# A change to a kernel

A Trainium2 kernel in raw Bass. Each change is traced through the code before it is run; then its result is given, and at the end why.

## The inputs

From the reference program:

~~~python
kernel_name = 'mk_adaln_d2_jaxref_r4_6ee579'
~~~

The reference program's inputs, by name, type and shape:

~~~text
L0_attn_x: float32 [4, 1024, 256]
L0_attn_wq: float32 [256, 256]
L0_attn_wk: float32 [256, 256]
L0_attn_wv: float32 [256, 256]
L0_ffn_w_gate: float32 [704, 256]
L0_ffn_w_up: float32 [704, 256]
L0_ffn_w_down: float32 [256, 704]
L0_c: float32 [4, 256]
L0_wmod: float32 [256, 1536]
L1_attn_W_attn: float32 [512, 256]
L1_attn_alpha: float32 []
L1_attn_beta: float32 []
L1_attn_gamma: float32 []
L1_ffn_ln1_g: float32 [256]
L1_ffn_ln1_b: float32 [256]
L1_ffn_ln2_g: float32 [256]
L1_ffn_ln2_b: float32 [256]
L1_ffn_Wq: float32 [256, 256]
L1_ffn_bq: float32 [256]
L1_ffn_Wk: float32 [256, 256]
L1_ffn_bk: float32 [256]
L1_ffn_Wv: float32 [256, 256]
L1_ffn_bv: float32 [256]
L1_ffn_Wp: float32 [256, 256]
L1_ffn_bp: float32 [256]
L1_ffn_gate_W: float32 [256, 8]
L1_ffn_gate_b: float32 [8]
L1_ffn_exp_W1: float32 [8, 256, 1024]
L1_ffn_exp_b1: float32 [8, 1024]
L1_ffn_exp_W2: float32 [8, 1024, 256]
L1_ffn_exp_b2: float32 [8, 256]
L1_c: float32 [4, 256]
L1_wmod: float32 [256, 1536]
~~~

## The kernel

This version passes the check below. Parts that the changes do not touch are left out, as marked.

~~~python
from contextlib import ExitStack
import concourse.bass as bass
from concourse import mybir
F32 = mybir.dt.float32
BF16 = mybir.dt.bfloat16
I32 = mybir.dt.int32
U32 = mybir.dt.uint32
ALU = mybir.AluOpType
ACT = mybir.ActivationFunctionType
AX = mybir.AxisListType
P = 128
B, T, D = 4, 1024, 256
# ... lines 13 to 69 left out
class Side:
    def __init__(self, eng, full, free, banks, per_batch, batch):
        self.eng, self.full, self.free, self.banks = eng, full, free, banks
# ... lines 73 to 75 left out
    def wait_free(self):
        if self.n >= len(self.banks):
            self.eng.wait_ge(self.free, self.batch * self.per_batch + (self.n + 1 - len(self.banks)))
    def wait_full(self):
        self.eng.wait_ge(self.full, self.batch * self.per_batch + (self.n + 1))
# ... lines 81 to 83 left out
def build(nc, A, out):
    ctx = ExitStack()
    with ctx:
        def sb(name, shape, dt=F32):
            return ctx.enter_context(nc.sbuf_tensor(name, shape, dt))
        def sem(name):
            return ctx.enter_context(nc.semaphore(name))
# ... lines 91 to 219 left out
        bpart = parts[0:BR, 0, :, 0:P]
        bias_d = nc.dram_tensor("bias_d", [NPART, BR, P], BF16).ap()
        mod_d = nc.dram_tensor("mod_d", [B, 2 * MODS * D], F32).ap()
        parts_d = nc.dram_tensor("parts_d", [2, D, NPART, T], BF16).ap()
        mrow_d = nc.dram_tensor("mrow_d", [NPART, UNITS, P], BF16).ap()
        base_d = nc.dram_tensor("base_d", [B, T, D], F32).ap()
        flat_d = nc.dram_tensor("flat_d", [B, T, D], F32).ap()
        xs_d = nc.dram_tensor("xs_d", [SLOTS, D], F32).ap()
        ys_d = nc.dram_tensor("ys_d", [SLOTS, D], F32).ap()
        s_w = sem("weights_in")
        s_const = sem("constants_made")
        s_wld = sem("ffn_weight_in")
        s_wq = sem("ffn_weight_quantised")
        s_wt = sem("ffn_weight_turned")
        s_wc = sem("ffn_weight_copied")
        s_cs = sem("silu_c_made")
# ... lines 236 to 242 stand in the diff
        s_mv = sem("moments_made")
        s_rstd = sem("rstd_made")
        s_h = sem("tokens_made")
        v_full, v_free = sem("v_slot_full"), sem("v_slot_free")
        a_full, a_free = sem("a_slot_full"), sem("a_slot_free")
        o_full, o_free = sem("o_slot_full"), sem("o_slot_free")
        s_scores = sem("scores_ready")
        s_bias = sem("exp_bias_ready")
        s_exp = sem("exp_done")
        s_masked = sem("exp_masked")
        s_silu = sem("silu_done")
        s_hid = sem("hidden_made")
        s_split = sem("q_k_rounded")
        s_parts = sem("parts_made")
        s_pout = [sem("parts0_stored"), sem("parts1_stored")]
        s_stack = [sem(f"stack{n}_in") for n in range(NSTACK)]
# ... lines 259 to 277 left out
        s_counts = sem("counts_made")
        s_route = sem("route_made")
        s_wdiff = sem("logits_subtracted")
        s_wexpd = sem("logits_exponent")
        s_fl = [sem("flat0_in"), sem("flat1_in")]
        s_sent = [sem("rows0_sent"), sem("rows1_sent")]
        s_xg = [sem("x0_in"), sem("x1_in")]
        s_tx, s_xTc = sem("x_turned"), sem("x_copied")
        s_mid, s_gelu = sem("mid_summed"), sem("gelu_done")
        s_tm, s_midT = sem("mid_turned"), sem("mid_copied")
        s_y2, s_yo = sem("expert_out_summed"), sem("expert_out_copied")
        s_ys = [sem("y0_stored"), sem("y1_stored")]
        s_got = [sem(f"rows_got{k}") for k in range(CB_SLOTS)]
        s_rest = [sem(f"rest_in{k}") for k in range(CB_SLOTS)]
        s_cmb = sem("rows_combined")
# ... lines 293 to 299 stand in the diff
        A_L0 = 4 + 8 + sum(-(-(j + 1) // 4) for j in range(TT)) + 4 + 2 * TT
        A_PB = A_L0 + 4 + 8 + 4 + 8 + 4 + 4
        O_PB = 2 * TT + TT + TT + 1
        H_PB = 6
        LN_PB = 6
        STACK_IN = 2 * (1 + len(PAIRS)) * 16
# ... lines 306 to 317 stand in the diff
                sp.wait_ge(s_cmb, t + 1)
                sp.dma_start(out[t // TT, t % TT * P:(t % TT + 1) * P], cmb[:, 2, t % CB_SLOTS])\
                  .then_inc(s_fin[t % CB_SLOTS], 16)
            for name, dst in (("wq", w0[:, 0]), ("wk", w0[:, 1]), ("wv", w0[:, 2]), ("wa", wa[:]),
                              ("Wq", w1[:, 0]), ("Wk", w1[:, 1]), ("Wv", w1[:, 2]), ("Wp", w1[:, 3]),
                              ("gate_W", gate_w[:])):
                sp.dma_start(dst, A[name].rearrange("(c p) n -> p c n", p=P)).then_inc(s_w, 16)
            for i, name in enumerate(("ln1_g", "ln1_b", "ln2_g", "ln2_b", "bv", "bp")):
                sp.dma_start(rows[:, i, :], A[name].partition_broadcast(P)).then_inc(s_w, 16)
            sp.dma_start(gate_b[:], A["gate_b"].partition_broadcast(P)).then_inc(s_w, 16)
            for i, name in enumerate(("bq", "bk")):
                sp.dma_start(bqk[:, i, :], A[name].rearrange("(c p) -> p c", p=P),
                             allow_slow_non_contiguous=True).then_inc(s_w, 16)
            for i, name in enumerate(("alpha", "beta", "gamma")):
                sp.dma_start(abg[:, i:i + 1], A[name].partition_broadcast(P)).then_inc(s_w, 16)
# ... lines 333 to 340 left out
                if m:
                    sp.wait_ge(s_wq, m)
                sp.dma_start(raw_weight(t1, m), A[name].rearrange("(g p) n -> p g n", p=WP if m < 2 else P))\
                  .then_inc(s_wld, 16)
            sp.wait_ge(s_modw, 1)
            sp.dma_start(mod_d, mod[0:B].rearrange("b l m d -> b (l m d)")).then_inc(s_mods, 16)
            sp.wait_ge(s_bsplit, 1)
            sp.dma_start(bias_d.rearrange("n r p -> r n p"), bpart).then_inc(s_bst, 16)
            sp.wait_ge(s_bst, 16)
            sp.wait_ge(s_mods, 16)
            sp.wait_ge(s_wc, 3)
            sp.wait_ge(s_const, 1)
            sp.dma_start(xs_d.rearrange("(t p) d -> p t d", p=P),
                         zero[:].unsqueeze(1).broadcast_to([P, TILES, D])).then_inc(s_zeros, 16)
            with sp.Fori(0, B) as b:
# ... lines 356 to 363 stand in the diff
                        sp.wait_ge(s_parts, i * 8 + (n + 1))
                        sp.dma_start(parts_d[k, m * P:(m + 1) * P, :, half * BANK:(half + 1) * BANK], parts[:, n % 2]).then_inc(s_pout[n % 2], 16)
                        if n % 4 == 3:
                            for p in s_pout:
                                sp.wait_ge(p, i * 64 + 32 * (n // 4 + 1))
                            for g in ((0,), range(1, NSTACK))[n // 4]:
                                stack(i, g)
                    for g in range(GROUPS):
                        maxima(i, g)
                        if g >= 1 and g - 1 + NSTACK < GROUPS:
                            sp.wait_ge(s_av, i * (GROUPS * PIECES) + g * PIECES)
                            stack(i, g - 1 + NSTACK)
                def stack(i, g):
                    w = HG * HD
                    for k, dst in ((0, qs[g % NSTACK]), (1, ks[g % NSTACK])):
                        src = parts_d[k, g * w:(g + 1) * w]
                        sp.dma_start(dst[0:NPART * HD], src.rearrange("(g d) n t -> (d n) g t", d=HD))\
                          .then_inc(s_stack[g % NSTACK], 16)
                        for r, pair in enumerate(PAIRS):
                            sp.dma_start(dst[(NPART + r) * HD:(NPART + r + 1) * HD],
                                         src[:, part_at(k, pair[k])].rearrange("(g d) t -> d g t", d=HD))\
                              .then_inc(s_stack[g % NSTACK], 16)
                def maxima(i, g):
                    sp.wait_ge(s_mrow, i * GROUPS + (g + 1))
                    if g:
                        sp.wait_ge(s_min, i * (16 * GROUPS) + 16 * g)
                    sp.dma_start(mrow_d.rearrange("n u q -> u n q"), mrow[:]).then_inc(s_mst, 16)
                    sp.wait_ge(s_mst, i * (16 * GROUPS) + 16 * (g + 1))
# ... lines 392 to 408 stand in the diff
                    sp.wait_ge(s_sent[c % 2], 32 * TT * (c // 2))
                sp.dma_start(fl[:, c % 2], flat_d[c].rearrange("(t p) d -> p t d", p=P)).then_inc(s_fl[c % 2], 16)
                if c == 1:
                    sp.dma_start(b1s[:].rearrange("n e h -> n (e h)"),
                                 bias_d.rearrange("n r p -> n (r p)")[:, 0:NE * HID]).then_inc(s_wexp, 16)
                    sp.dma_start(b2s[:].rearrange("n e h -> n (e h)"),
                                 bias_d.rearrange("n r p -> n (r p)")[:, NE * HID:]).then_inc(s_wexp, 16)
                    sp.dma_start(gb4[:], mod_d[:, (MODS + GB) * D:(MODS + GB + 1) * D].partition_broadcast(P))\
                      .then_inc(s_wexp, 16)
                    for e in range(NE):
                        sp.dma_start(W1s[:, e], A["W1"][e].rearrange("(c p) n -> p c n", p=P)).then_inc(s_wexp, 16)
                        sp.dma_start(W2s[:, e], A["W2"][e].rearrange("(c p) n -> p c n", p=P)).then_inc(s_wexp, 16)
            for p in s_sent:
                sp.wait_ge(p, 32 * TT * (B // 2))
            def x_in(j, half, k):
# ... lines 424 to 456 left out
        def _(pool):
# ... lines 458 to 474 left out
                               pattern=[[1, P]], channel_multiplier=-1)
            pool.affine_select(out=downto[:], in_=downto[:], compare_op=ALU.is_ge, fill=0.0, base=0,
                               pattern=[[-1, P]], channel_multiplier=1)
            for g in range(2):
                pool.memset(vg[:, g, :, :, HD:HD + 1], 1.0)
            pool.affine_select(out=mask_q[:], in_=mask_q[:], compare_op=ALU.is_ge, fill=NEG, base=0,
                               pattern=[[-1, P]], channel_multiplier=1)
            pool.affine_select(out=mask_k[:], in_=mask_k[:], compare_op=ALU.is_ge, fill=NEG, base=0,
                               pattern=[[1, P]], channel_multiplier=-1)
            pool.drain().then_inc(s_const, 1)
            def roots(b, n):
                pool.wait_ge(s_mv, b * LN_PB + (n + 1))
                pool.tensor_tensor(rstd[:], mv[:, :, 1], eps[:], ALU.add)
                pool.drain()
                pool.tensor_tensor(rstd[:], rstd[:], mhalf[:], ALU.pow)
# ... lines 490 to 505 stand in the diff
                            pool.wait_ge(s_av, i * (GROUPS * PIECES) + (g - 1) * PIECES)
                        w = HG * HD
                        for t in range(TT):
                            pool.tensor_tensor(vg[:, g % 2, t, :, 0:HD],
# ... lines 510 to 515 stand in the diff
                                       ALU.add)
                    pool.drain()
                pool.drain().then_inc(s_prefix, 1)
                for k in ks:
# ... lines 520 to 534 stand in the diff
            pool.memset(ones3[:], 1.0)
            pool.drain().then_inc(s_mconst, 1)
            pool.wait_ge(s_route, 1)
            pool.wait_ge(s_zeros, 16)
            for c in range(B):
                pool.wait_ge(s_fl[c % 2], 16 * (c // 2 + 1))
                for t in range(TT):
                    for n in range(2):
                        tile = c * TT + t
                        pool.indirect_dma_start(
                            xs_d, bass.IndirectOffsetOnAxis(ap=slot_i[:, n, tile:tile + 1], axis=0),
                            fl[:, c % 2, t], None).then_inc(s_sent[c % 2], 16)
            for t in range(NTT):
                k, r = t % CB_SLOTS, t // CB_SLOTS
                if r:
                    pool.wait_ge(s_cmb, t - CB_SLOTS + 1)
# ... lines 551 to 558 left out
        def _(act):
# ... lines 560 to 563 left out
                if m < 2:
                    for c in range(KC):
                        act.copy(wgu[:, m, c, 0:5 * WP], ps[:, 2 * c, 0:5 * WP])
                        act.copy(wgu[:, m, c, 5 * WP:], ps[:, 2 * c + 1, 0:(WG - 5) * WP])
                else:
                    for c in range(IC):
                        act.copy(wdn[0:IW[c], c], ps[0:IW[c], c // 2, c % 2 * D:c % 2 * D + D])
                act.drain().then_inc(s_wc, 1)
            with act.Fori(0, B) as b:
                a = Side(act, a_full, a_free, A_BANKS, A_PB, b)
                vs = Side(act, v_full, v_free, V_BANKS, V_PB, b)
                hs = Side(act, h_full, h_free, H_BANKS, HS_PB, b)
                def turned(dst):
                    for c in range(KC):
                        for half in range(T // BANK):
                            a.wait_full()
# ... lines 580 to 586 stand in the diff
                    act.wait_ge(s_bias, b * TT + (j + 1))
                    act.activation(E[:, j % 2], bank2(V_BANKS[j % 2]), ACT.Exp, bias=nb[:, j:j + 1], scale=SCALE0,
                                   accum_out=rsum[:, j:j + 1]).then_inc(s_exp, 1)
                exp(0)
                for j in range(TT):
                    if j + 1 < TT:
                        exp(j + 1)
                    for i0 in range(0, j + 1, 4):
                        k = min(4, j + 1 - i0)
                        a.wait_full()
# ... lines 597 to 603 stand in the diff
                    vs.wait_full()
                    act.activation(t1[:, t % 2 * INNER:(t % 2 + 1) * INNER], bank2(vs.bank())[:, 0:INNER], ACT.Silu)\
                       .then_inc(s_silu, 1)
                    vs.next(2)
                    hdT = (kT_flat, qT_flat)[t % 2][:, 0:IC * P].rearrange("p (c t) -> p c t", t=P)
                    a.wait_full()
                    act.copy(hdT[:, 0:4], ps[:, a.bank()].rearrange("p (i j) -> p i j", j=P)).then_inc(a_free, 1)
                    a.next()
                    a.wait_full()
# ... lines 613 to 621 stand in the diff
                        if n >= 2:
                            act.wait_ge(s_pout[n % 2], i * 64 + 16 * (n // 2))
                            act.wait_ge(s_parts, i * 8 + (n - 1))
                        add = bqk[:, k, m:m + 1] if biased else 0.0
                        a.wait_full()
                        act.activation(qf[:, n % 2], ps[:, a.bank()], ACT.Identity, bias=add)
                        act.activation(parts[:, n % 2, part_at(k, 0)], ps[:, a.bank()], ACT.Identity, bias=add)
                        act.drain().then_inc(s_split, 1)
                        act.sem_inc(a_free, 1)
                        a.next()
                    for n in range(GROUPS * len(STEPS) + 1):
                        if n < GROUPS * len(STEPS):
                            qc, kt = STEPS[n % len(STEPS)]
                            off = max(0, kt * P - qc * BANK)
                            for piece in range(n * HG, (n + 1) * HG):
                                hs.wait_full()
                                if piece >= ER:
                                    act.wait_ge(s_av, i * (GROUPS * PIECES) + (piece - ER + 1))
                                act.activation(er[:, piece % ER, off:], ps[:, hs.bank(), off:], ACT.Exp, scale=SCALE1)\
                                   .then_inc(h_free, 1)
                                hs.next()
                        if n and (n - 1) % len(STEPS) in LAST_STEP:
                            g, qc = (n - 1) // len(STEPS), STEPS[(n - 1) % len(STEPS)][0]
                            act.wait_ge(s_av, i * (GROUPS * PIECES) + n * HG)
                            if g or qc:
                                before = ("products", g - (qc == 0), (qc - 1) % CHUNKS)
# ... lines 648 to 661 stand in the diff
                act.wait_ge(s_tx, j + 1)
                act.copy(xgT[:, k], ps[:, 4 + k, 0:D]).then_inc(s_xTc, 1)
            def gelu(j, k, early=False):
                act.wait_ge(s_mid, j + 1)
                if not early:
                    act.wait_ge(s_tm, j - 1)
                act.activation(mid[:, k], bank2(0), ACT.Gelu).then_inc(s_gelu, 1)
            act.wait_ge(s_sent[0], 32 * TT * (B // 2))
            act.wait_ge(s_sent[1], 32 * TT * (B // 2))
            x_copy(0, 0)
            act.preload_act_table(ACT.Gelu)
            gelu(0, 0, early=True)
            x_copy(1, 1)
            gelu(1, 1, early=True)
            with act.Fori(1, TILES // 2) as half:
                for k in range(2):
# ... lines 678 to 681 left out
        def _(dve):
# ... lines 683 to 743 left out
            with dve.Fori(0, B) as b:
# ... lines 745 to 750 left out
                    dve.drain()
                    for t in range(TT):
                        dve.bn_aggr(mv[:, t], st[:, t])
                    dve.drain().then_inc(s_mv, 1)
                    dve.wait_ge(s_rstd, b * LN_PB + (n + 1))
                    for t in range(TT):
                        dve.tensor_scalar(dst[:, t], src[:, t], mv[:, t, 0:1], rstd[:, t:t + 1],
                                          ALU.subtract, ALU.mult)
                    dve.drain()
                def affine(dst, src, scale, shift):
                    dve.tensor_tensor(dst, src, scale.unsqueeze(1).broadcast_to(tiles), ALU.mult)
                    dve.drain()
                    dve.tensor_tensor(dst, dst, shift.unsqueeze(1).broadcast_to(tiles), ALU.add)
                    dve.drain()
                dve.wait_ge(s_x, (b + 1) * 32)
# ... lines 766 to 772 stand in the diff
                       .then_inc(v_free, 1)
                    vs.next()
                def bias(j):
                    dve.wait_ge(s_scores, b * TT + (j + 1))
                    dve.reduce_max(mneg[:, j:j + 1], bank2(V_BANKS[j % 2]), AX.X, negate=True)
                    dve.drain()
                    dve.tensor_scalar(nb[:, j:j + 1], mneg[:, j:j + 1], SCALE0, None, ALU.mult).then_inc(s_bias, 1)
                def gated(t, part, factor, gate):
                    y = tx[:, t % 2]
                    dve.scalar_tensor_tensor(out=y, in0=part, scalar=factor, in1=gate, op0=ALU.mult, op1=ALU.mult)\
                       .then_inc(o_free, 1)
                    dve.drain()
                    dve.tensor_tensor(x[:, t], x[:, t], y, ALU.add)
                bias(0)
                for j in range(TT):
                    if j + 1 < TT:
                        bias(j + 1)
                    dve.wait_ge(s_exp, b * TT + (j + 1))
                    dve.reciprocal(rinv[:, j:j + 1], rsum[:, j:j + 1])
                    dve.drain()
# ... lines 793 to 799 stand in the diff
                nb_h = TT * D // FPB
                quantise(hb, t1[:].rearrange("p (n k) -> p n k", k=FPB), t2[:].rearrange("p (n k) -> p n k", k=FPB),
                         hb, nb_h)
                dve.drain().then_inc(s_h, 1)
                def hidden(t):
                    gate, up = vs.bank(), V_BANKS[1]
                    vs.next()
                    vs.wait_full()
                    vs.next()
                    dve.wait_ge(s_silu, b * TT + (t + 1))
                    hid = t2[:, 0:INNER]
                    dve.tensor_tensor(hid, t1[:, t % 2 * INNER:(t % 2 + 1) * INNER], bank2(up)[:, 0:INNER], ALU.mult)\
                       .then_inc(v_free, 2)
                    dve.drain()
                    def blocks(ap):
                        return ap.rearrange("p (n k) -> p n k", k=FPB)
                    if t >= 2:
                        dve.wait_ge(a_full, b * A_PB + (A_L0 - 2 * TT) + 2 * (t - 1))
                    quantise(blocks(hid), blocks(v[:].rearrange("p t d -> p (t d)")[:, 0:INNER]),
                             blocks(t2[:, INNER:2 * INNER]), blocks(t3[:, t % 2 * INNER:(t % 2 + 1) * INNER]),
                             INNER // FPB)
                    dve.drain().then_inc(s_hid, 1)
                def ffn_out(t):
                    os.wait_full()
                    y = tx[:, t % 2]
                    dve.tensor_tensor(y, ps[:, os.bank(), 0:D], mod[:, 0, GB], ALU.mult).then_inc(o_free, 1)
                    os.next()
                    dve.drain()
                    dve.tensor_tensor(x[:, t], x[:, t], y, ALU.add)
                for t in range(TT):
                    hidden(t)
# ... lines 831 to 841 stand in the diff
                        p0, p1, p2 = (parts[:, n % 2, part_at(n // 2 % 2, j)] for j in range(NPART))
                        r = qf[:, n % 2]
                        dve.tensor_tensor(r, r, p0, ALU.subtract)
                        dve.drain()
                        dve.tensor_copy(p1, r)
                        dve.drain()
                        dve.tensor_tensor(p2, r, p1, ALU.subtract)
                        dve.drain().then_inc(s_parts, 1)
                    if after_split:
                        after_split()
                    def max_unit(g, m):
                        n = P * (m % TT + 1)
                        dve.reduce_max(mcol[:, g % 2, m:m + 1], bank2(vs.bank())[:, 0:n], AX.X, negate=True)\
                           .then_inc(v_free, 1)
                    def split_maxima(g):
# ... lines 857 to 897 left out
                           .then_inc(o_free, 1)
                        os.next()
                    dve.drain()
                    dve.scalar_tensor_tensor(out=t1v, in0=h[:], scalar=abg[:, 0:1], in1=t1v, op0=ALU.mult, op1=ALU.add)
                    dve.drain()
                    dve.tensor_tensor(t1v, t1v, mod[:, 1, GA].unsqueeze(1).broadcast_to(tiles), ALU.mult)
                    dve.drain()
                    dve.tensor_tensor(x[:], x[:], t1v, ALU.add)
                def add_heads(qc):
                    part = y[:, 4 * qc:4 * qc + 4]
                    dve.scalar_tensor_tensor(out=part, in0=part, scalar=abg[:, 1:2], op0=ALU.mult, op1=ALU.mult,
                                             in1=mod[:, 1, GA].unsqueeze(1).broadcast_to([P, 4, D]))
                    dve.drain()
                    dve.tensor_tensor(x[:, 4 * qc:4 * qc + 4], x[:, 4 * qc:4 * qc + 4], part, ALU.add)
                t2v = t2[:].rearrange("p (t d) -> p t d", d=D)
# ... lines 913 to 925 stand in the diff
                                      rows[:, 4].unsqueeze(1).broadcast_to([P, 4, D]), ALU.add).then_inc(v_free, 1)
                    vs.next()
# ... lines 928 to 934 stand in the diff
                    os.next()
                dve.drain()
                dve.tensor_tensor(h[:], h[:], rows[:, 5].unsqueeze(1).broadcast_to(tiles), ALU.add)
                dve.drain()
                t1v = t1[:].rearrange("p (t d) -> p t d", d=D)
                dve.tensor_tensor(t1v, h[:], mod[:, 1, GB].unsqueeze(1).broadcast_to(tiles), ALU.mult)
                dve.drain()
                dve.tensor_tensor(x[:], x[:], t1v, ALU.add)
                dve.drain().then_inc(s_store, 1)
                norm(h, t2v, 5)
                affine(t2v, t2v, rows[:, 2], rows[:, 3])
                dve.drain().then_inc(s_store, 1)
                dve.sem_inc(s_h, 1)
                os.wait_full()
                dve.tensor_tensor(lg[:], ps[:, os.bank(), 0:TT * NE].rearrange("p (t e) -> p t e", e=NE),
                                  gate_b[:].unsqueeze(1).broadcast_to([P, TT, NE]), ALU.add).then_inc(o_free, 1)
                os.next()
                dve.drain()
                for t in range(TT):
                    dve.max(m8[:, t], lg[:, t])
                dve.drain()
                for t in range(TT):
                    dve.max_index(i8[:, t], m8[:, t], lg[:, t])
# ... lines 958 to 964 stand in the diff
            for n, one in enumerate((hot1, hot2)):
                dve.tensor_tensor(one[:], iota_e[:].unsqueeze(1).broadcast_to(full),
                                  top_i[:, :, n:n + 1].broadcast_to(full), ALU.is_equal)
            dve.tensor_tensor(wdiff[:], top_v[:, :, 1], top_v[:, :, 0], ALU.subtract).then_inc(s_wdiff, 1)
            dve.drain()
            dve.tensor_tensor(hot[:], hot1[:], hot2[:], ALU.add)
            dve.drain().then_inc(s_hot, 1)
            dve.wait_ge(s_wexpd, 1)
            dve.tensor_scalar(wt[:, 1], wdiff[:], 1.0, None, ALU.add)
            dve.drain()
            dve.reciprocal(wt[:, 0], wt[:, 1])
            dve.drain()
            dve.tensor_tensor(wt[:, 1], wdiff[:], wt[:, 0], ALU.mult)
            dve.wait_ge(s_counts, 1)
            dve.tensor_copy(tot[:].rearrange("p t e -> p (t e)"), ps[:, 1, 0:NTT * NE])
# ... lines 980 to 1060 left out
        def _(pe):
# ... lines 1062 to 1087 left out
            with pe.Fori(0, B) as b:
                a = Side(pe, a_full, a_free, A_BANKS, A_PB, b)
# ... lines 1090 to 1104 left out
                            a.wait_free()
                            for c in range(KC):
                                mm = pe.matmul(ps[:, a.bank()], w[:, c, c0 + m * P:c0 + (m + 1) * P],
                                               hT[:, c, half * BANK:(half + 1) * BANK],
                                               start=(c == 0), stop=(c == KC - 1))
                            mm.then_inc(a_full, 1)
                            a.next()
                def values(w):
                    for i in range(2):
                        vs.wait_free()
                        for t in range(4):
                            for c in range(KC):
                                mm = pe.matmul(bank2(vs.bank())[:, t * D:(t + 1) * D],
                                               hT[:, c, (4 * i + t) * P:(4 * i + t + 1) * P], w[:, c],
                                               start=(c == 0), stop=(c == KC - 1))
                        mm.then_inc(v_full, 1)
# ... lines 1121 to 1127 stand in the diff
                def scores(j):
                    if j < 2:
                        pe.wait_ge(v_free, b * V_PB + 2)
                        pe.wait_ge(a_free, b * A_PB + 12)
                    else:
                        pe.wait_ge(s_exp, b * TT + (j - 1))
                    for half in range(T // BANK):
                        for c in range(KC):
                            mm = pe.matmul(ps[:, V_BANKS[j % 2] + half], kT[:, c, j * P:(j + 1) * P],
                                           qT[:, c, half * BANK:(half + 1) * BANK], start=(c == 0), stop=(c == KC - 1))
                    mm.then_inc(s_scores, 1)
                scores(0)
                scores(1)
                for j in range(TT):
                    pe.wait_ge(s_masked, b * TT + (j + 1))
                    for i0 in range(0, j + 1, 4):
                        a.wait_free()
                        for i in range(i0, min(i0 + 4, j + 1)):
                            mm = pe.transpose(ps[:, a.bank(), (i - i0) * P:(i - i0 + 1) * P],
                                              E[:, j % 2, i * P:(i + 1) * P], ident[:])
                        mm.then_inc(a_full, 1)
                        a.next()
                    if j + 2 < TT:
                        scores(j + 2)
                    pe.wait_ge(a_free, b * A_PB + a.n)
                    os.wait_free()
                    for i in range(j + 1):
# ... lines 1155 to 1161 stand in the diff
                def gate_up(t):
                    for m in range(2):
                        vs.wait_free()
                        for lo, hi in ((0, BANK), (BANK, INNER)):
                            for c in range(KC):
                                mm = pe.matmul(bank2(vs.bank())[:, lo:hi], hT[:, c, t * P:(t + 1) * P],
                                               wgu[:, m, c, lo:hi], start=(c == 0), stop=(c == KC - 1))
                        mm.then_inc(v_full, 1)
                        vs.next()
                gate_up(0)
                for t in range(TT):
                    if t + 1 < TT:
                        gate_up(t + 1)
                    pe.wait_ge(s_hid, b * TT + (t + 1))
                    for i0 in (0, 4):
                        a.wait_free()
                        for i in range(i0, min(i0 + 4, IC)):
                            mm = pe.transpose(ps[0:IW[i], a.bank(), (i - i0) * P:(i - i0 + 1) * P],
                                              t3[:, t % 2 * INNER + i * P:t % 2 * INNER + i * P + IW[i]], ident[:])
                        mm.then_inc(a_full, 1)
                        a.next()
                    pe.wait_ge(a_free, b * A_PB + a.n)
                    os.wait_free()
                    hdT = (kT_flat, qT_flat)[t % 2][:, 0:IC * P].rearrange("p (c t) -> p c t", t=P)
                    for i in range(IC):
                        mm = pe.matmul(ps[:, os.bank(), 0:D], hdT[0:IW[i], i], wdn[0:IW[i], i],
# ... lines 1188 to 1198 stand in the diff
                    if sums:
                        pe.wait_ge(s_prefix, b + 1)
                        pre = t1[:].rearrange("p (t d) -> p t d", d=D)
                        for t in range(TT):
                            os.wait_free()
                            mm = pe.matmul(ps[:, os.bank(), 0:D], upto[:], h[:, t], start=True, stop=(t == 0))
                            if t:
                                mm = pe.matmul(ps[:, os.bank(), 0:D], ones[:], pre[:, t], start=False, stop=True)
                            mm.then_inc(o_full, 1)
                            os.next()
                    def max_unit(g, m):
                        if m == 0:
                            loads = g // NSTACK + 1
                            pe.wait_ge(s_stack[g % NSTACK], i * (stack_loads(g) * STACK_IN) + loads * STACK_IN)
                        hh, qt = m // TT, m % TT
                        q, k = qs[g % NSTACK], ks[g % NSTACK]
# ... lines 1215 to 1239 left out
                    def score_piece(g, n, hh):
                        qc, kt = STEPS[n]
                        off = max(0, kt * P - qc * BANK)
                        if n == 0 and hh == 0:
                            pe.wait_ge(s_min, i * (16 * GROUPS) + 16 * (g + 1))
                            if g == 0:
                                pe.wait_ge(s_one, b + 1)
                                pe.wait_ge(a_free, b * A_PB + a.n)
# ... lines 1248 to 1268 left out
                        for hh in range(HG):
                            mm = pe.matmul(ps[32 * hh:32 * hh + 32, YB, off:], vg[:, g % 2, kt, hh],
                                           er[:, (n * HG + hh) % ER, off:], start=(kt == 0), stop=(kt == last))
                            mm.then_inc(s_av, 1)
                    v0, h0 = vs.n, hs.n
                    for r in range(ROUNDS):
                        fills = v_round(r)
                        step = r - EXP0
                        for hh in range(HG):
                            if 0 <= step < GROUPS * len(STEPS):
                                score_piece(step // len(STEPS), step % len(STEPS), hh)
                            if hh == 2 and 1 <= step <= GROUPS * len(STEPS):
                                product_step((step - 1) // len(STEPS), (step - 1) % len(STEPS))
                            if hh != 2 and fills:
                                v_fill(*fills.pop(0))
# ... lines 1284 to 1297 stand in the diff
                for t in range(TT):
                    os.wait_free()
                    for c in range(KC):
                        mm = pe.matmul(ps[:, os.bank(), 0:D], hT[:, c, t * P:(t + 1) * P], w1[:, 3, c],
                                       start=(c == 0), stop=(c == KC - 1))
                    mm.then_inc(o_full, 1)
                    os.next()
                pe.wait_ge(s_h, b * H_PB + 6)
                turn(t2v)
                pe.wait_ge(a_free, b * A_PB + a.n)
                os.wait_free()
                for t in range(TT):
                    for c in range(KC):
                        mm = pe.matmul(ps[:, os.bank(), t * NE:(t + 1) * NE], hT[:, c, t * P:(t + 1) * P],
# ... lines 1312 to 1318 stand in the diff
              .then_inc(s_counts, 1)
            pe.wait_ge(s_route, 1)
            pe.wait_ge(s_wexp, 16 * (3 + 2 * NE))
            def expert(j):
                return pe.value_load(te_i[0:1, bass.ds(j, 1)] if not isinstance(j, int) else te_i[0:1, j:j + 1],
                                     min_val=0, max_val=NE - 1)
            def up(j, half, k, early=False):
                pe.wait_ge(s_xg[k], half * 16 + 16)
                if not early:
                    pe.wait_ge(s_xTc, j - 1)
                for c in range(KC):
                    mm = pe.transpose(ps[:, 4 + k, c * P:(c + 1) * P], xg[:, k, c * P:(c + 1) * P], ident[:])
                mm.then_inc(s_tx, 1)
                e = expert(j)
                pe.wait_ge(s_xTc, j + 1)
# ... lines 1334 to 1406 left out
~~~

## The check

Each version is built for the chip and then run in the instruction-level simulator with its race detector on. The run must end, and the outputs must be finite and agree with the reference within bounds. A version can fail by a data race, a semaphore race, a deadlock, NaN or inf, wrong values, a read of memory that it has not written, or a refusal by the build. The simulator fills memory that was never written with NaN and refuses most reads of bytes that still belong to an earlier tile. The race detector takes semaphore waits and drains, with what follows from them, as order. Queue order serves between TensorE's matmuls and transposes, except in the row-tile case below; on another engine it does not order a compute instruction's write after an earlier compute instruction's read, whatever the distance. It also counts as data races, when nothing orders them, two engines on one PSUM bank and 32-partition quadrant, reads included; two matmuls from different row tiles of one tiling mode into one bank and quadrant; and two Pool instructions in which different Q7 cores both read or both write the same 16 partitions, the cores being counted from each operand's start partition. A wait on an engine's compute instruction covers its earlier compute instructions. Most reads of SBUF or PSUM bytes last written under another tensor's name are refused, padding included.

## Change 1, to the kernel above

~~~diff
--- before.py
+++ after.py
@@ -236,7 +236,7 @@
         s_modp = sem("mod_summed")
         s_modw = sem("mod_rows_made")
         s_mods = sem("mod_stored")
-        s_phase = sem("phase_ended")
+        s_batch = sem("batch_ended")
         s_seen = sem("batch_end_seen")
         s_x = sem("batch_in")
         s_out = sem("batch_out")
@@ -293,7 +293,6 @@
         s_fin = [sem(f"result_stored{k}") for k in range(CB_SLOTS)]
         s_bout = sem("rows_stored")
         W_TOTAL = 16 * (9 + 6 + 1 + 2 + 3 + 2 + 2 * MP)
-        NPH = 8
         HS_PB = 2 * GROUPS * PIECES
         V_L0 = 2 + 2 * TT
         V_PB = V_L0 + 2 + 2 * len(V_ORDER)
@@ -306,12 +305,12 @@
         def stack_loads(g):
             return len(range(g % NSTACK, GROUPS, NSTACK))
         block = ctx.enter_context(nc.Block())
-        def phase_end(eng, b, ph):
+        def batch_end(eng, b):
             if eng is nc.sync:
-                eng.sem_inc(s_phase, 1)
+                eng.sem_inc(s_batch, 1)
             else:
-                eng.drain().then_inc(s_phase, 1)
-            eng.wait_ge(s_phase, b * (5 * NPH) + 5 * (ph + 1))
+                eng.drain().then_inc(s_batch, 1)
+            eng.wait_ge(s_batch, b * 5 + 5)
         @block.sync
         def _(sp):
             def result_out(t):
@@ -356,8 +355,6 @@
                 sp.dma_start(x[:], A["x"][bass.ds(b, 1)].rearrange("o (t p) d -> p (o t) d", p=P)).then_inc(s_x, 16)
                 sp.dma_start(mod[:].rearrange("p l m d -> p (l m d)"),
                              mod_d[bass.ds(b, 1)].rearrange("o m -> (o m)").partition_broadcast(P)).then_inc(s_x, 16)
-                for ph in range(4):
-                    phase_end(sp, b, ph)
                 def heads(i):
                     for n in range(8):
                         m, k, half = n // 4, n // 2 % 2, n % 2
@@ -392,17 +389,14 @@
                     sp.dma_start(qs[g % NSTACK][STACK:STACK + NPART],
                                  mrow_d.rearrange("n (g t) q -> n g (t q)", g=HG)).then_inc(s_min, 16)
                 heads(b * 2)
-                phase_end(sp, b, 4)
-                phase_end(sp, b, 5)
                 heads(b * 2 + 1)
-                phase_end(sp, b, 6)
                 sp.wait_ge(s_store, b * 2 + 1)
                 sp.dma_start(base_d[bass.ds(b, 1)].rearrange("o (t p) d -> p (o t) d", p=P), x[:]).then_inc(s_bout, 16)
                 sp.wait_ge(s_store, b * 2 + 2)
                 sp.dma_start(flat_d[bass.ds(b, 1)].rearrange("o (t p) d -> p (o t) d", p=P),
                              t2[:].rearrange("p (t d) -> p t d", d=D)).then_inc(s_bout, 16)
                 sp.wait_ge(s_bout, (b + 1) * 32)
-                phase_end(sp, b, 7)
+                batch_end(sp, b)
                 sp.sem_inc(s_seen, 1)
             for c in range(B):
                 if c >= 2:
@@ -490,16 +484,12 @@
                 pool.drain().then_inc(s_rstd, 1)
             with pool.Fori(0, B) as b:
                 roots(b, 0)
-                phase_end(pool, b, 0)
                 for j in range(TT):
                     pool.wait_ge(s_exp, b * TT + (j + 1))
                     blk = E[:, j % 2, j * P:(j + 1) * P]
                     pool.tensor_tensor(blk, blk, downto[:], ALU.mult).then_inc(s_masked, 1)
-                phase_end(pool, b, 1)
                 roots(b, 1)
-                phase_end(pool, b, 2)
                 roots(b, 2)
-                phase_end(pool, b, 3)
                 def heads(i, values):
                     for g in range(GROUPS):
                         if g >= 2:
@@ -510,6 +500,7 @@
                                                values[:, t, g * w:(g + 1) * w].rearrange("p (g d) -> p g d", d=HD),
                                                zero[:, 0:w].rearrange("p (g d) -> p g d", d=HD), ALU.add)
                         pool.drain().then_inc(s_vg, 1)
+                pool.wait_ge(s_h, b * H_PB + 3)
                 pre = t1[:].rearrange("p (t d) -> p t d", d=D)
                 for t in range(1, TT):
                     pool.tensor_tensor(pre[:, t], pre[:, t - 1] if t > 1 else h[:, 0], h[:, t - 1] if t > 1 else zero[:],
@@ -520,15 +511,12 @@
                     pool.memset(k[STACK:STACK + NPART], 1.0)
                 pool.drain().then_inc(s_one, 1)
                 heads(b * 2, h)
-                phase_end(pool, b, 4)
                 roots(b, 3)
                 roots(b, 4)
-                phase_end(pool, b, 5)
                 pool.wait_ge(s_vf, b + 1)
                 heads(b * 2 + 1, v)
-                phase_end(pool, b, 6)
                 roots(b, 5)
-                phase_end(pool, b, 7)
+                batch_end(pool, b)
             pool.iota(iota_e[:], [[1, NE]], base=0, channel_multiplier=0, allow_small_or_imprecise_dtypes=True)
             pool.iota(iota_t[:], [[1, TILES]], base=0, channel_multiplier=0, allow_small_or_imprecise_dtypes=True)
             pool.iota(iota_n[:], [[P, NTT]], base=0, channel_multiplier=0, allow_small_or_imprecise_dtypes=True)
@@ -580,7 +568,6 @@
                             act.copy(dst[:, c, half * BANK:(half + 1) * BANK], ps[:, a.bank()]).then_inc(a_free, 1)
                             a.next()
                 turned(hT)
-                phase_end(act, b, 0)
                 turned(qT)
                 turned(kT)
                 def exp(j):
@@ -597,7 +584,6 @@
                         act.copy(ET[:, j % 2, i0:i0 + k], ps[:, a.bank(), 0:k * P].rearrange("p (i j) -> p i j", j=P))\
                            .then_inc(a_free, 1)
                         a.next()
-                phase_end(act, b, 1)
                 turned(hT)
                 vs.next(2)
                 for t in range(TT):
@@ -613,9 +599,7 @@
                     act.copy(hdT[:, 4, :], ps[:, a.bank(), 0:P])
                     act.copy(hdT[0:IW[5], 5, :], ps[0:IW[5], a.bank(), P:2 * P]).then_inc(a_free, 1)
                     a.next()
-                phase_end(act, b, 2)
                 turned(hT)
-                phase_end(act, b, 3)
                 def heads(i, biased, v0):
                     for n in range(8):
                         m, k = n // 4, n // 2 % 2
@@ -648,14 +632,11 @@
                                 act.wait_ge(v_full, b * V_PB + (v0 + V_ORDER.index(before) + 1))
                             act.copy(yT[:], ps[:, YB]).then_inc(s_yT, 1)
                 heads(b * 2, False, V_L0)
-                phase_end(act, b, 4)
                 turned(hT)
-                phase_end(act, b, 5)
                 heads(b * 2 + 1, True, V_L0 + len(V_ORDER) + 2)
-                phase_end(act, b, 6)
                 turned(hT)
                 turned(hT)
-                phase_end(act, b, 7)
+                batch_end(act, b)
             act.wait_ge(s_wdiff, 1)
             act.activation(wdiff[:], wdiff[:], ACT.Exp).then_inc(s_wexpd, 1)
             def x_copy(j, k):
@@ -766,7 +747,6 @@
                 norm(x, h, 0)
                 affine(h[:], h[:], mod[:, 0, CA], mod[:, 0, SA])
                 dve.drain().then_inc(s_h, 1)
-                phase_end(dve, b, 0)
                 for i in range(2):
                     vs.wait_full()
                     dve.tensor_copy(v[:, 4 * i:4 * i + 4].rearrange("p t d -> p (t d)"), bank2(vs.bank()))\
@@ -793,7 +773,6 @@
                     os.wait_full()
                     gated(j, ps[:, os.bank(), 0:D], rinv[:, j:j + 1], mod[:, 0, GA])
                     os.next()
-                phase_end(dve, b, 1)
                 norm(x, h, 1)
                 affine(h[:], h[:], mod[:, 0, CB], mod[:, 0, SB])
                 hb = h[:].rearrange("p t (n k) -> p (t n) k", k=FPB)
@@ -831,11 +810,9 @@
                     if t >= 1:
                         ffn_out(t - 1)
                 ffn_out(TT - 1)
-                phase_end(dve, b, 2)
                 norm(x, h, 2)
                 affine(h[:], h[:], mod[:, 1, CA], mod[:, 1, SA])
                 dve.drain().then_inc(s_h, 1)
-                phase_end(dve, b, 3)
                 def heads(i, after_split=None, half_done=None):
                     for n in range(8):
                         dve.wait_ge(s_split, i * 8 + (n + 1))
@@ -913,13 +890,11 @@
                 dve.reciprocal(cg[:], cnt[:])
                 dve.drain()
                 heads(b * 2, means, add_heads)
-                phase_end(dve, b, 4)
                 norm(x, h, 3)
                 affine(h[:], h[:], mod[:, 1, CB], mod[:, 1, SB])
                 norm(h, t2v, 4)
                 affine(t2v, t2v, rows[:, 0], rows[:, 1])
                 dve.drain().then_inc(s_h, 1)
-                phase_end(dve, b, 5)
                 for i in range(2):
                     vs.wait_full()
                     dve.tensor_tensor(v[:, 4 * i:4 * i + 4], bank2(vs.bank()).rearrange("p (t d) -> p t d", d=D),
@@ -928,7 +903,6 @@
                 dve.drain().then_inc(s_vf, 1)
                 heads(b * 2 + 1)
                 dve.drain().then_inc(s_h, 1)
-                phase_end(dve, b, 6)
                 for t in range(TT):
                     os.wait_full()
                     dve.tensor_tensor(h[:, t], ps[:, os.bank(), 0:D], h[:, t], ALU.add).then_inc(o_free, 1)
@@ -958,7 +932,7 @@
                 dve.drain()
                 dve.tensor_copy(top_v[:, bass.ds(b * TT, TT)], m8[:, :, 0:2])
                 dve.tensor_copy(top_i[:, bass.ds(b * TT, TT)], i8[:, :, 0:2])
-                phase_end(dve, b, 7)
+                batch_end(dve, b)
             dve.wait_ge(s_mconst, 1)
             dve.tensor_tensor(strict[:], upto[:], ident[:], ALU.subtract)
             full = [P, NTT, NE]
@@ -1121,7 +1095,7 @@
                         vs.next()
                 pe.wait_ge(s_h, b * H_PB + 1)
                 turn(h)
-                phase_end(pe, b, 0)
+                pe.wait_ge(a_free, b * A_PB + a.n)
                 project(w0[:, 0])
                 project(w0[:, 1])
                 values(w0[:, 2])
@@ -1155,7 +1129,6 @@
                         mm = pe.matmul(ps[:, os.bank(), 0:D], ET[:, j % 2, i], v[:, i], start=(i == 0), stop=(i == j))
                     mm.then_inc(o_full, 1)
                     os.next()
-                phase_end(pe, b, 1)
                 pe.wait_ge(s_h, b * H_PB + 2)
                 turn(h)
                 pe.wait_ge(a_free, b * A_PB + a.n)
@@ -1188,11 +1161,10 @@
                                        start=(i == 0), stop=(i == IC - 1))
                     mm.then_inc(o_full, 1)
                     os.next()
-                phase_end(pe, b, 2)
                 pe.wait_ge(s_h, b * H_PB + 3)
                 turn(h)
-                phase_end(pe, b, 3)
                 def heads(i, wq, wk, sums=False):
+                    pe.wait_ge(a_free, b * A_PB + a.n)
                     for m in range(KC):
                         project(*wq, [m])
                         project(*wk, [m])
@@ -1284,14 +1256,12 @@
                         while fills:
                             v_fill(*fills.pop(0))
                 heads(b * 2, (wa, 0), (wa, D), sums=True)
-                phase_end(pe, b, 4)
                 pe.wait_ge(s_h, b * H_PB + 4)
                 t2v = t2[:].rearrange("p (t d) -> p t d", d=D)
                 turn(t2v)
-                phase_end(pe, b, 5)
+                pe.wait_ge(a_free, b * A_PB + a.n)
                 values(w1[:, 2])
                 heads(b * 2 + 1, (w1[:, 0], 0), (w1[:, 1], 0))
-                phase_end(pe, b, 6)
                 pe.wait_ge(s_h, b * H_PB + 5)
                 turn(y)
                 pe.wait_ge(a_free, b * A_PB + a.n)
@@ -1312,7 +1282,7 @@
                                        gate_w[:, c], start=(c == 0), stop=(c == KC - 1))
                 mm.then_inc(o_full, 1)
                 os.next()
-                phase_end(pe, b, 7)
+                batch_end(pe, b)
             pe.wait_ge(s_hot, 1)
             pe.matmul(ps[:, 0, 0:NTT * NE], strict[:], hot[:].rearrange("p t e -> p (t e)"), start=True, stop=True)
             pe.matmul(ps[:, 1, 0:NTT * NE], ones[:], hot[:].rearrange("p t e -> p (t e)"), start=True, stop=True)\
~~~

### Trace

1. The hunks in order.
- `s_phase` becomes `s_batch`, `NPH` goes, and `phase_end` becomes `batch_end`, which waits at `b * 5 + 5`.
- SP loses phases 0 to 6 and keeps one end per batch.
- Pool loses seven barriers and gains `pool.wait_ge(s_h, b * H_PB + 3)` before writing `pre` (t1) and `ks`.
- ACT loses seven barriers (hT, qT, kT, t1, parts, er).
- DVE loses seven barriers, each with the `drain()` inside it (x, h, v, tx, st).
- PE loses seven and gains `a_free` waits after `turn(h)`, at the start of `heads`, and before `values(w1[:, 2])`.

2. Can different increments meet the `s_batch` wait? In batch 0 each of five engines adds 1, then waits for 5. None can add a second time before all five have added. Batch 1 waits for 10 and batch 3 for 20, by the same argument. The count is sound, and the drain on the four compute engines stays.

3. Does PE read hT too early? After the first `turn(h)`, a.n is 4, and `pe.wait_ge(a_free, b * A_PB + a.n)` demands four ACT copies. The projections then add 8. `scores(0)` waits for `a_free` at 12 and `v_free` at 2, which covers kT, qT and v. The third and fourth turns are followed by the new waits in `heads` or before `values`. Closed.

4. May ACT overwrite hT while PE still multiplies with it? `turned(hT)` starts at `a.wait_full()`, met by a PE transpose queued after the old matmuls. A wait on an engine's compute instruction covers its earlier compute instructions, so the overwrite is ordered.

5. May `gate_up(0)` overwrite a V bank that ACT or DVE still reads? The scores do not count in `vs`, so its own wait is weak. PE has passed `s_masked` for j = 7, which follows `s_exp` for j = 7, and that exponent waited for `s_bias`. PE has also passed `s_h` at 2. Both readers are finished.

6. Pool's new wait: the `s_h` increments per batch are norm 0 (1), quantised h (2), norm 2 (3), t2v (4), heads (5) and the last `sem_inc` (6). At 3, DVE has consumed every Silu result in t1 and every FFN output through `os.wait_full()`, so PE's reads of `kT_flat`, `qT_flat` and t3 are past too. Writing t1 and `ks` there is ordered, and h holds the norm 2 result. This closes well.

7. Second `heads`: Pool writes vg for g = 0 and 1 without an `s_av` wait, but after `s_vf`. DVE raises that after the first heads' results, so PE's reads of vg are done. ACT's first parts writes for i = 2b+1 follow `a_full` from PE, which follows `s_h` 4. That follows the first heads' stacks, which SP issued only after its `s_pout` waits. SP's new `parts_d` stores follow `s_parts` of the new i; the old stack loads were awaited by PE before `s_mrow`. Ordered.

8. Next, the drains that went with the DVE barriers. Phase 0's removal follows `dve.drain().then_inc(s_h, 1)`, and so do the removals of phases 3, 5 and 6. Those four leave no undrained write.

9. Phase 1's removal: the attention loop ends, for j = 7, with `gated(7, ...)`:
- the product into `tx[:, 1]`,
- `dve.drain()`,
- `dve.tensor_tensor(x[:, t], x[:, t], y, ALU.add)` with t = 7, and no drain after it.

The next statement is now `norm(x, h, 1)`. Formerly `eng.drain().then_inc(s_phase, 1)` and the wait stood between.

10. Does `norm` itself settle that write before it reads x? Its first lines are left out. What is printed begins with `dve.drain()`, then `dve.bn_aggr(mv[:, t], st[:, t])`, so the statistics into st come from src before that drain. The left-out stretch after `with dve.Fori(0, B) as b:` is six lines, which must hold the `vs` and `os` Sides, the `def`, the loop and the statistics instruction. That leaves about one line, and `tiles` is also a name needing a definition somewhere. A leading drain is not shown and cannot be assumed. In the passing code every call was preceded by a drain, a barrier or the `s_x` wait, so none was needed.

11. With t = 7, the statistics read `x[:, 7]` seven instructions after the write, with only other DVE reads between. Does queue order carry a read after a write on VectorE? The Trainium skill page on VectorE's perf modes says the pipeline flush between ops does not make a same-engine read-after-write safe; it measured stale reads and treats a semaphore as needed. It also measured that one intervening DVE op removed the staleness, so silicon might give right values here. The check, however, takes waits and drains as order, and the kernel drains before each such read in the printed code, as in `bn_aggr` after the statistics.

12. Can another semaphore order it? The add into `x[:, 7]` has no `then_inc`, and the first cross-engine wait inside `norm` is `s_rstd`, after the statistics. Nothing printed covers it.

13. The same shape recurs once, and perhaps a second time. `ffn_out(TT - 1)` ends in an undrained add into `x[:, 7]`, followed by `norm(x, h, 2)`. `heads(b * 2, means, add_heads)` is followed by `norm(x, h, 3)`, and `add_heads` ends in an undrained add into four x tiles; whether `heads` drains after it is in left-out lines.

14. Weighing: the cross-engine orders close through `s_h`, `a_free`, `s_av` and the full/free pairs. The open place is the read of x by `norm` on DVE after the undrained residual add, first after attention in batch 0. It occurs on every schedule, since both instructions sit on one queue. A drain hidden at the head of `norm` would turn the forecast into a pass. The forecast is a data race on x.

Verdict before the run: it fails with a data race (chance of passing: 36 in 100).

### Result

The version failed with a data race.

~~~text
RaceCondition: Single-core race (core 0)
READ(x) without proper synchronization with prior op WRITE(x) which is DVE instruction #129, but this READ is only synchronized with DVE instructions through #128.
Prior Instruction I-4890 : DVE TensorTensor out=[dt.float32@x_set+1792:[[2048, 128], [1, 256]]] in=[dt.float32@x_set+1792:[[2048, 128], [1, 256]], dt.float32@tx_set+256:[[512, 128], [1, 256]]] op=AluOpType.add 
Current Instruction I-4898 : DVE BNStats out=[dt.float32@st_set+42:[[48, 128], [1, 6]]] in=[dt.float32@x_set+1792:[[2048, 128], [1, 256]]] 
~~~

## Trying a fix

Steps 9 and 11 found it: offset 1792 is 7 * 256, so write I-4890, DVE #129, is the add into `x[:, 7]`, and I-4898 reads it into st+42; order reaches #128. Step 13's `ffn_out` place needs the same drain; after `add_heads` the lack is likely.

~~~diff
--- before.py
+++ after.py
@@ -774,4 +774,5 @@
                     gated(j, ps[:, os.bank(), 0:D], rinv[:, j:j + 1], mod[:, 0, GA])
                     os.next()
+                dve.drain()
                 norm(x, h, 1)
                 affine(h[:], h[:], mod[:, 0, CB], mod[:, 0, SB])
@@ -811,4 +812,5 @@
                         ffn_out(t - 1)
                 ffn_out(TT - 1)
+                dve.drain()
                 norm(x, h, 2)
                 affine(h[:], h[:], mod[:, 1, CA], mod[:, 1, SA])
@@ -891,4 +893,5 @@
                 dve.drain()
                 heads(b * 2, means, add_heads)
+                dve.drain()
                 norm(x, h, 3)
                 affine(h[:], h[:], mod[:, 1, CB], mod[:, 1, SB])
~~~

Each drain finishes the residual adds before `norm` reads x, which is all that the removed barriers gave DVE's own queue there. No semaphore count changes, and a drain that waits on nothing cannot deadlock. The remaining risk is a second, cross-engine fault that the first one hid, in left-out lines or in tensors sharing memory. The printed orders through `s_h`, `a_free` and `s_av` close, so a pass is the likelier end. Chance of passing: 77 in 100.

The patched version passed the check.

The pass confirms that three bare drains cure the reported race and that the check finds no second fault behind it; the patched version was not run on a chip. The drains before `norm(x, h, 1)` and `norm(x, h, 2)` follow printed undrained adds. No run tested a hunk alone, and the drain before `norm(x, h, 3)` rests on left-out lines, as the cause's "likely" says, so it may be surplus. All removed barriers stay out; only DVE's own queue pauses.

## Why change 1 failed

The rule is the check's, confirmed by the message: on VectorE only waits and drains order a read after a write. Before the change the drain inside `phase_end(dve, b, 1)` gave that order, and the one inside `phase_end(dve, b, 2)` gave it after `ffn_out(TT - 1)`. Of the two adds the message names attention's, the first on the queue.

A chip is likely unharmed: by the measurement that step 11 cites, one intervening DVE op removed the staleness, and here seven appear to intervene. This pair on a chip: not run.

The trace in hindsight. Steps 9 to 12 decided it: the undrained add, the drain lost with phase 1, and no other order.
- Step 11 is false where it puts the read "seven instructions after the write, with only other DVE reads between". I-4898 minus I-4890 is 8; the seven between, apparently BNStats, also write st.

Step 10 rested on the left-out head of `norm`, and its line budget was a guess; the result settles that no effective drain stood there. Step 13's `ffn_out` place is sound by the printed lines, and the patched version drains it. Its `heads` place rested on left-out lines; the patched version drains there too, so whether the failing version needed it stays unshown.

To carry over. When a barrier containing a drain is removed, check each engine's undrained accesses against its own later accesses to the same bytes across the old boundary, where either one writes, besides the cross-engine waits. Between TensorE's matmuls and transposes queue order serves, except for two matmuls from different row tiles of one tiling mode into one bank and quadrant.
